# A change to a kernel

A Trainium2 kernel in Tile for eight cores. Each change is traced through the code before it is run; then its result is given, and at the end why.

## The inputs

From the reference program:

~~~python
kernel_name = 'mk_adj_ffn_d2_adj_r2_ffb9df'
~~~

The reference program's inputs, by name, type and shape, before any split over the cores:

~~~text
x: bfloat16 [2048, 128]
adj: bfloat16 [2048, 2048]
L0_gnn_W: bfloat16 [128, 128]
L0_gnn_bias: bfloat16 [128]
L0_gnn_b: bfloat16 [1]
L0_ffn_gate_w: bfloat16 [128, 16]
L0_ffn_gate_b: bfloat16 [16]
L0_ffn_w1: bfloat16 [16, 128, 256]
L0_ffn_w2: bfloat16 [16, 128, 256]
L0_ffn_w3: bfloat16 [16, 256, 128]
L1_gnn_W1: bfloat16 [64, 128]
L1_gnn_W2: bfloat16 [64, 64]
L1_gnn_W3: bfloat16 [64, 128]
L1_gnn_U1: bfloat16 [2, 128, 128]
L1_gnn_U2: bfloat16 [2, 128, 128]
L1_gnn_ln_g: bfloat16 [128]
L1_gnn_ln_b: bfloat16 [128]
L1_ffn_Wr: bfloat16 [128, 8]
L1_ffn_br: bfloat16 [8]
L1_ffn_W1: bfloat16 [8, 128, 256]
L1_ffn_b1: bfloat16 [8, 256]
L1_ffn_W2: bfloat16 [8, 256, 128]
L1_ffn_b2: bfloat16 [8, 128]
L1_ffn_gamma: bfloat16 [128]
L1_ffn_beta: bfloat16 [128]
~~~

## The kernel

This version passes the check below. Parts that the changes do not touch are left out, as marked.

~~~python
import math
from contextlib import ExitStack
import concourse.bass as bass
from concourse import mybir
from concourse.masks import make_identity
F = mybir.ActivationFunctionType
A = mybir.AluOpType
AX = mybir.AxisListType
BF = mybir.dt.bfloat16
F32 = mybir.dt.float32
PSUM = bass.MemoryType.PSUM
GROUPS = [list(range(8))]
NB = 16
ROWS = ("core_a", "core_b", "hbm")
EPS = 1e-5
N_BISECT = 8
RANGE = 2304.0
def input_shard_spec():
    return {"adj": (ROWS, None)}
def kernel(tc, ins, outs):
    nc = tc.nc
    out = outs[0]
    ins = {k: h[tuple(slice(None) for _ in h.shape)] for k, h in ins.items()}
    v, s, g, pe, sy = nc.vector, nc.scalar, nc.gpsimd, nc.tensor, nc.sync
    es = ExitStack()
    with es:
        const = es.enter_context(tc.tile_pool(name="const", bufs=1))
        act = es.enter_context(tc.tile_pool(name="act", bufs=1))
        wk = es.enter_context(tc.tile_pool(name="wk", bufs=2))
        sm = es.enter_context(tc.tile_pool(name="sm", bufs=3))
        s0es = ExitStack()
        es.enter_context(s0es)
        s0 = s0es.enter_context(tc.tile_pool(name="s0", bufs=1))
        pid = sy.partition_id()
        x_all = s0.tile([128, 8, 2, 128], BF, name="x_all")
# ... lines 36 to 38 left out
        x_own = act.tile([128, 2, 128], BF, name="x_own")
# ... lines 40 to 43 left out
        adj = s0.tile([128, 2, 2048], BF, name="adj")
        sy.dma_start(out=adj[:], in_=ins["adj"].rearrange("(p a) j -> p a j", a=2))
        def load(name, shape, ap, eng=sy):
            t = const.tile(shape, BF, name=name)
            eng.dma_start(out=t[:], in_=ap)
            return t
        b0 = load("b0", [128, 1], ins["L0_gnn_b"].partition_broadcast(128))
        W0 = load("W0", [128, 128], ins["L0_gnn_W"])
        bias0 = load("bias0", [128, 128], ins["L0_gnn_bias"].partition_broadcast(128))
        gw = load("gw", [128, 16], ins["L0_ffn_gate_w"])
        gb = load("gb", [1, 16], ins["L0_ffn_gate_b"].unsqueeze(0))
        w1 = load("w1", [128, 16, 256], ins["L0_ffn_w1"].rearrange("e d h -> d e h"))
        w2 = load("w2", [128, 16, 256], ins["L0_ffn_w2"].rearrange("e d h -> d e h"))
# ... lines 57 to 64 left out
        Wr = load("Wr", [128, 8], ins["L1_ffn_Wr"])
        br = load("br", [1, 8], ins["L1_ffn_br"].unsqueeze(0))
        F1 = load("F1", [128, 8, 256], ins["L1_ffn_W1"].rearrange("e d f -> d e f"))
        F2 = load("F2", [128, 8, 2, 128], ins["L1_ffn_W2"].rearrange("e (p q) o -> p e q o", q=2))
# ... lines 69 to 71 left out
        f1r = s0.tile([128, 8, 256], BF, name="f1r")
        sy.dma_start(out=f1r[:], in_=ins["L1_ffn_W1"][:, 0, :].partition_broadcast(128))
        g.tensor_tensor(F1[:], F1[:], f1r[:], A.subtract)
        sy.dma_start(out=F1[0:1], in_=ins["L1_ffn_b1"].unsqueeze(0))
        ident = const.tile([128, 128], BF, name="ident")
        make_identity(nc, ident[:])
        identf = const.tile([128, 128], F32, name="identf")
        v.tensor_copy(identf[:], ident[:])
        ones_row = const.tile([1, 256], BF, name="ones_row")
        v.memset(ones_row[:], 1.0)
        mhalf = const.tile([128, 2], F32, name="mhalf")
        v.memset(mhalf[:], -0.5)
        Ghi = const.tile([128, 128], BF, name="Ghi")
        Glo = const.tile([128, 128], BF, name="Glo")
        WT = const.tile([128, 5, 128], BF, name="WT")
        adjT = act.tile([128, NB, 2, 128], BF, name="adjT")
        x1 = act.tile([128, 2, 128], F32, name="x1")
        x2 = act.tile([128, 2, 128], F32, name="x2")
        x3 = act.tile([128, 2, 128], F32, name="x3")
        def ln_stats(src, n, tag):
            st = sm.tile([128, n, 6], F32, name="st_" + tag)
            mv = sm.tile([128, n, 2], F32, name="mv_" + tag)
            for k in range(n):
                v.bn_stats(st[:, k, :], src[:, k, :])
                v.bn_aggr(mv[:, k, :], st[:, k, :])
            return mv
        def layernorm2(src, dst_fn, tag):
            mv = ln_stats(src, 2, tag)
            ve = sm.tile([128, 2], F32, name="ve_" + tag)
            v.tensor_scalar(ve[:], mv[:, :, 1], EPS, None, A.add)
            rs = sm.tile([128, 2], F32, name="rs_" + tag)
            g.tensor_tensor(rs[:], ve[:], mhalf[:], A.pow)
            for a in range(2):
                v.tensor_scalar(dst_fn(a), src[:, a, :], mv[:, a, 0:1], rs[:, a : a + 1], A.subtract, A.mult)
        with ExitStack() as ph:
            p_tr = ph.enter_context(tc.tile_pool(name="p_tr", bufs=2, space=PSUM))
            p_s = ph.enter_context(tc.tile_pool(name="p_s", bufs=2, space=PSUM))
            p_acc = ph.enter_context(tc.tile_pool(name="p_acc", bufs=1, space=PSUM))
            wk0 = ph.enter_context(tc.tile_pool(name="wk0", bufs=2))
# ... lines 111 to 113 left out
            sdo = sm.tile([128, 2], F32, name="sdo")
            s.activation(sdo[:], mvo[:, :, 1], F.Sqrt, scale=128.0)
            ve = s0.tile([128, NB], F32, name="ve_all")
            v.tensor_scalar(ve[:], mv[:, :, 1], EPS, None, A.add)
            sd = sm.tile([128, 2, NB], F32, name="sd")
            s.activation(sd[:, 1, :], mv[:, :, 1], F.Sqrt, scale=128.0)
            s.activation(sd[:, 0, :], ve[:], F.Sqrt)
            rro = sm.tile([128, 2], F32, name="rro")
            v.reciprocal(rro[:], sdo[:])
            xno = wk.tile([128, 2, 128], BF, name="xno")
            for a in range(2):
                v.tensor_scalar(xno[:, a, :], x_own[:, a, :], mvo[:, a, 0:1], rro[:, a : a + 1], A.subtract, A.mult)
            rr = sm.tile([128, 2, NB], F32, name="rr")
            v.reciprocal(rr[:, 1], sd[:, 1])
            x0W = s0.tile([128, NB, 132], BF, name="x0W")
            g.memset(x0W[:, :, 128:132], 1.0)
            xn = s0.tile([128, NB, 128], BF, name="xn")
# ... lines 131 to 133 left out
            cr = sm.tile([128, NB], F32, name="cr")
            v.tensor_tensor(cr[:], rr[:, 0], sd[:, 1], A.mult)
            b8 = const.tile([128, 1], F32, name="b8")
            v.tensor_scalar(b8[:], b0[:], 0.125, None, A.mult)
            xb1 = wk.tile([128, 2, 128], F32, name="xb1")
            g.tensor_tensor(xb1[:], x_own[:], bias0[:].unsqueeze(1).to_broadcast([128, 2, 128]), A.add)
            adjr = adj[:].rearrange("q c (r p a) -> q c r a p", r=8, a=2)
            for k4 in range(4):
                pt = p_tr.tile([128, 4, 2, 128], BF, name="pt")
# ... lines 143 to 147 left out
            ptw = p_tr.tile([128, 8, 128], BF, name="pt")
# ... lines 149 to 151 left out
            xnT = s0.tile([128, NB, 128], BF, name="xnT")
            xnoT = wk.tile([128, 2, 128], BF, name="xnoT")
            pt = p_tr.tile([128, 4, 2, 128], BF, name="pt")
# ... lines 155 to 157 left out
            o_ps = [p_acc.tile([128, 132], F32, name=f"o_ps{a}") for a in range(2)]
            xno_flat = xnoT[:].rearrange("p a q -> p (a q)")
            for k4 in range(4):
                pt = p_tr.tile([128, 4, 128], BF, name="pt")
# ... lines 162 to 164 left out
                sp = p_s.tile([128, 4, 256], F32, name="sp")
                for kk in range(4):
                    pe.matmul(sp[:, kk, :], lhsT=xnT[:, k4 * 4 + kk, :], rhs=xno_flat, start=True, stop=True)
                th = wk0.tile([128, 4, 256], F32, name="th")
                s.activation(th[:], sp[:], F.Tanh, scale=b8[:, 0:1])
                ex = wk0.tile([128, 4, 256], BF, name="ex")
                s.activation(ex[:], th[:], F.Exp, scale=8.0)
                pw = p_tr.tile([128, 4, 128], F32, name="pt")
# ... lines 173 to 177 left out
                am = wk0.tile([128, 4, 2, 128], BF, name="am")
# ... lines 179 to 191 left out
            for a in range(2):
                rz = sm.tile([128, 1], F32, name="rz")
                v.reciprocal(rz[:], o_ps[a][:, 128:129])
                v.scalar_tensor_tensor(x1[:, a, :], o_ps[a][:, 0:128], rz[:, 0:1], xb1[:, a, :], A.mult, A.add)
            ptw = p_tr.tile([128, 8, 128], BF, name="pt")
# ... lines 197 to 199 left out
            tps = p_tr.tile([64, 128], F32, name="pt")
            pe.matmul(tps[:], lhsT=A2[:], rhs=A3[:], start=True, stop=True)
            Thi = wk.tile([64, 128], BF, name="Thi")
            Tlo = wk.tile([64, 128], BF, name="Tlo")
            v.tensor_copy(Thi[:], tps[:])
            v.tensor_tensor(Tlo[:], tps[:], Thi[:], A.subtract)
            gps = p_tr.tile([128, 128], F32, name="pt")
# ... lines 207 to 211 left out
        with ExitStack() as ph:
            p_h = ph.enter_context(tc.tile_pool(name="p_h", bufs=2, space=PSUM))
            p_m = ph.enter_context(tc.tile_pool(name="p_m", bufs=2, space=PSUM))
            p_o = ph.enter_context(tc.tile_pool(name="p_o", bufs=1, space=PSUM))
            wk1 = ph.enter_context(tc.tile_pool(name="wk1", bufs=3))
            lg = p_m.tile([128, 2, 16], F32, name="m")
# ... lines 218 to 221 left out
            xl = wk.tile([128, 2, 128], BF, name="xl")
            layernorm2(x1, lambda a: xl[:, a, :], "f0")
            pt = p_m.tile([128, 2, 128], BF, name="m")
            for a in range(2):
                pe.transpose(pt[:, a, :], xl[:, a, :], ident[:])
            xlT = act.tile([128, 256], BF, name="xlT")
            v.tensor_copy(xlT[:], pt[:].rearrange("p a q -> p (a q)"))
            m8 = sm.tile([128, 2, 8], F32, name="gm8")
# ... lines 230 to 233 left out
            gd = sm.tile([128, 2], F32, name="gd")
            v.tensor_tensor(gd[:], m8[:, :, 0], m8[:, :, 1], A.subtract)
            gt = sm.tile([128, 2], F32, name="gt")
            s.activation(gt[:], gd[:], F.Tanh, scale=0.5)
            g2 = sm.tile([128, 2], F32, name="g2")
            v.tensor_scalar(g2[:], gt[:], -0.5, 0.5, A.mult, A.add)
            DA = sm.tile([128, 2, 16], F32, name="DA")
            DB = sm.tile([128, 2, 16], F32, name="DB")
            D = wk.tile([128, 2, 16], BF, name="D")
            for a in range(2):
                v.tensor_scalar(DB[:, a, :], lg[:, a, :], m8[:, a, 0:1], gt[:, a : a + 1], A.is_ge, A.mult)
            for a in range(2):
                v.tensor_scalar(DA[:, a, :], lg[:, a, :], m8[:, a, 1:2], g2[:, a : a + 1], A.is_ge, A.mult)
            v.tensor_tensor(D[:], DA[:], DB[:], A.add)
            po = p_o.tile([128, 2, 128], F32, name="po")
            def expert_out(e, hd):
                for a in range(2):
                    for q in range(2):
                        pe.matmul(
                            po[:, a, :], lhsT=hd[:, q, a * 128 : a * 128 + 128], rhs=w3[:, e, q, :],
                            start=(e == 0 and q == 0 and a == 0), stop=(e == 15 and q == 1 and a == 1),
                        )
            pend = []
            for e2 in range(8):
                dps = p_m.tile([128, 2, 256], F32, name="m")
                for ee in range(2):
                    e = 2 * e2 + ee
                    for a in range(2):
                        pe.matmul(
                            dps[:, ee, a * 128 : a * 128 + 128],
                            lhsT=D[:, a, e : e + 1].to_broadcast([128, 128]), rhs=ident[:], start=True, stop=True,
                        )
                Db = wk1.tile([128, 2, 256], BF, name="Db")
                s.copy(Db[:], dps[:])
                xs = wk1.tile([128, 2, 256], BF, name="xs")
                v.tensor_tensor(xs[:], Db[:], xlT[:].unsqueeze(1).to_broadcast([128, 2, 256]), A.mult)
                for ee in range(2):
                    e = 2 * e2 + ee
                    h1 = p_h.tile([128, 2, 256], F32, name="h1")
                    h2 = p_h.tile([128, 2, 256], F32, name="h2")
                    for q in range(2):
                        pe.matmul(h1[:, q, :], lhsT=w1[:, e, q::2], rhs=xlT[:], start=True, stop=True)
                    for q in range(2):
                        pe.matmul(h2[:, q, :], lhsT=w2[:, e, q::2], rhs=xs[:, ee, :], start=True, stop=True)
                    sl = wk1.tile([128, 2, 256], BF, name="sl")
                    s.activation(sl[:], h1[:], F.Silu)
                    hd = wk1.tile([128, 2, 256], BF, name="hd")
                    v.tensor_tensor(hd[:], h2[:], sl[:], A.mult)
                    pend.append((e, hd))
                    if len(pend) > 1:
                        expert_out(*pend.pop(0))
            expert_out(*pend.pop(0))
            junk = sm.tile([128, 1], F32, name="junk0")
            s.activation(junk[:], sl[:, 0, 0:1], F.Exp)
            for a in range(2):
                v.tensor_tensor(x2[:, a, :], po[:, a, :], x1[:, a, :], A.add)
        with ExitStack() as ph:
            p_f = ph.enter_context(tc.tile_pool(name="p_f", bufs=2, space=PSUM))
            s2 = ph.enter_context(tc.tile_pool(name="s2", bufs=1))
            def send(cc, n, dst, src):
                inc = cc.remote_dma_broadcast_einops(dst, src, remote_sem=cc.sems[n], repeat="R p c -> S p R c")
                cc.wait_inc(cc.sems[n], inc, acquire=[dst])
            def transpose_own(src, dst, copy):
                pt = p_f.tile([128, 2, 128], BF, name="pf")
                for a in range(2):
                    pe.transpose(pt[:, a, :], src[:, a, 0:128], ident[:])
                copy(dst[:], pt[:].rearrange("p a q -> p (a q)"))
            zero8 = const.tile([128, 8], F32, name="zero8")
            v.memset(zero8[:], 0.0)
            Xo = [act.tile([128, 264], BF, name=f"Xo{k}") for k in range(2)]
            Xfo = [act.tile([128, 264], BF, name=f"Xfo{k}") for k in range(2)]
            XoT = [act.tile([128, 256], BF, name=f"XoT{k}") for k in range(2)]
            XfT = [act.tile([128, 256], BF, name=f"XfT{k}") for k in range(2)]
            Xg0 = s2.tile([128, 8, 264], BF, name="Xg0")
            Xfg = s2.tile([128, 8, 264], BF, name="Xfg")
            XTg = [s2.tile([128, 2, 8, 128], BF, name=f"XTg{k}") for k in range(2)]
            XU = s2.tile([128, NB, 132], BF, name="XU")
            hh0 = s2.tile([128, 2, 128], F32, name="hh0")
            hh = s2.tile([128, 2, 128], F32, name="hh")
            def r3(t):
                return t[:].rearrange("p (a c) -> p a c", a=2)
            for t in Xo[:1] + Xfo[:1]:
                g.memset(r3(t)[:, :, 128:132], 1.0)
            g.memset(XU[:, :, 128:132], 1.0)
            layernorm2(x2, lambda a: r3(Xo[0])[:, a, 0:128], "g")
            PTs = [s2.tile([128, 256], BF, name=f"PT{k}") for k in range(2)]
            def flip(step, a):
                pt = p_f.tile([128, 128], BF, name="pf")
                pe.transpose(pt[:], r3(Xo[step])[:, a, 0:128], ident[:])
                v.tensor_copy(XoT[step][:, a * 128 : a * 128 + 128], pt[:])
            def project(step, a):
                c = slice(a * 128, a * 128 + 128)
                pp = p_f.tile([128, 128], F32, name="pf")
                pe.matmul(pp[:], lhsT=Ghi[:], rhs=XoT[step][:, c], start=True, stop=False)
                pe.matmul(pp[:], lhsT=Glo[:], rhs=XoT[step][:, c], start=False, stop=True)
                v.tensor_copy(PTs[step][:, c], pp[:])
            rdeg = act.tile([128, 2], F32, name="rdeg")
            def propagate_f(step, src_g, src_own):
                sg = src_g[:].rearrange("p r (a c) -> p (r a) c", a=2)
                so = r3(src_own)
                pf = {}
                def piece(a, k4):
                    def run():
                        if k4 == 0:
                            pf[a] = p_f.tile([128, 132], F32, name="pf")
                            pe.matmul(pf[a][:, 0:129], lhsT=ident[:], rhs=so[:, a, 0:129], start=True, stop=False)
                        for k in range(4 * k4, 4 * k4 + 4):
                            pe.matmul(pf[a][:, 0:129], lhsT=adjT[:, k, a, :], rhs=sg[:, k, 0:129], start=False, stop=(k == NB - 1))
                        if k4 == 3:
                            if step == 0:
                                v.reciprocal(rdeg[:, a : a + 1], pf[a][:, 128:129])
                            s.activation(r3(Xfo[step])[:, a, 0:128], pf[a][:, 0:128], F.Copy, scale=rdeg[:, a : a + 1])
                    return run
                return [piece(a, k4) for a in range(2) for k4 in range(4)] + [
                    lambda: transpose_own(r3(Xfo[step]), XfT[step], s.copy)
                ]
            def attention(step, xg, finale, early, pe_fill):
                xt = XTg[step][:].rearrange("d a r c -> d (a r c)")
                PT = PTs[step]
                ET = s2.tile([128, 2, NB, 128], BF, name="ET")
                Es = [s2.tile([128, 2048], BF, name=f"E{a}") for a in range(2)]
                Z, T, t8, t, e8s = ([None, None] for _ in range(5))
                fill = []
                with tc.tile_pool(name=f"p_S{step}", bufs=3, space=PSUM, reuse_waits="tile") as p_S:
                    for a in range(2):
                        m24 = sm.tile([128, 24], F32, name=f"m24{a}")
                        parts = []
                        for h in range(2):
                            c0 = h * 1024
                            if a == 0 or h == 0:
                                parts.append((p_S.tile([128, 1024], F32, name="S"), c0, 1024))
                            else:
                                parts += [(p_f.tile([128, 512], F32, name="pf"), c0 + 512 * q, 512) for q in range(2)]
                        for n, (sp, c0, w) in enumerate(parts):
                            for q in range(0, w, 512):
                                pe.matmul(sp[:, q : q + 512], lhsT=PT[:, a * 128 : a * 128 + 128], rhs=xt[:, c0 + q : c0 + q + 512], start=True, stop=True)
                            v.max(m24[:, n * 8 : n * 8 + 8], sp[:])
                        m8 = sm.tile([128, 8], F32, name=f"m8{a}")
                        v.max(m8[:], m24[:, 0 : 8 * len(parts)])
                        nm = sm.tile([128, 1], F32, name=f"nm{a}")
                        v.tensor_scalar(nm[:], m8[:, 0:1], -1.0, None, A.mult)
                        zz = sm.tile([128, 3], F32, name=f"zz{a}")
                        e8s[a] = sm.tile([128, 8], BF, name=f"e8{a}")
                        for n, (sp, c0, w) in enumerate(parts):
                            s.activation(Es[a][:, c0 : c0 + w], sp[:], F.Exp, bias=nm[:, 0:1], accum_out=zz[:, n : n + 1])
                        s.activation(e8s[a][:], m8[:], F.Exp, bias=nm[:, 0:1])
                        Z[a] = sm.tile([128, 1], F32, name=f"Z{a}")
                        v.tensor_reduce(Z[a][:], zz[:, 0 : len(parts)], AX.X, A.add)
                        t[a] = sm.tile([128, 1], F32, name=f"t{a}")
                        v.tensor_scalar(t[a][:], Z[a][:], 0.1 / 2048 * math.sqrt(RANGE), None, A.mult)
                        T[a] = sm.tile([128, 1], F32, name=f"T{a}")
                        v.tensor_scalar(T[a][:], Z[a][:], 0.9, None, A.mult)
                        t8[a] = sm.tile([128, 1], F32, name=f"t8{a}")
                        fill += eight_boundary(a, e8s[a], T[a], t8[a])
                    early(e8s[1])
                    for a in range(2):
                        for h in range(2):
                            pt = p_S.tile([128, 8, 128], BF, name="S")
                            for kk in range(8):
                                k = h * 8 + kk
                                pe.transpose(pt[:, kk, :], Es[a][:, k * 128 : k * 128 + 128], ident[:])
                            if a == 0 or h == 0:
                                v.tensor_copy(ET[:, a, h * 8 : h * 8 + 8, :], pt[:])
                            else:
                                s.copy(ET[:, a, h * 8 : h * 8 + 8, :], pt[:])
                with tc.tile_pool(name=f"p_B{step}", bufs=2, space=PSUM, reuse_waits="tile") as p_B:
                    def spread(tb):
                        pb = p_B.tile([128, 8, 128], BF, name="tb")
                        pe.transpose(pb[:, 0, :], tb[:, 0:1].to_broadcast([128, 128]), ident[:])
                        return pb
                    Tb, dgs, Ms, acc, mts, dns = {}, {}, {}, {}, {}, {}
                    def begin(a):
                        tb = sm.tile([128, 1], BF, name=f"tb{a}")
                        v.tensor_copy(tb[:], t[a][:])
                        Tb[a] = spread(tb)
                    def probe(a, b0, b1):
                        if b0 == 0:
                            Ms[a] = wk.tile([128, NB, 128], BF, name=f"M{a}")
                            dgs[a] = p_B.tile([128, 128], F32, name="m")
                        v.tensor_tensor(
                            Ms[a][:, b0:b1, :], ET[:, a, b0:b1, :],
                            Tb[a][:, 0, :].unsqueeze(1).to_broadcast([128, b1 - b0, 128]), A.is_gt,
                        )
                        for b in range(b0, b1):
                            pe.matmul(dgs[a][:], lhsT=Ms[a][:, b, :], rhs=ET[:, a, b, :], start=(b == 0), stop=(b == NB - 1))
                    def finish(a, k):
                        r = RANGE ** (0.5 ** (k + 2))
                        last = k + 1 == N_BISECT
                        Fk = sm.tile([128, 1], F32, name=f"Fk{a}")
                        up = sm.tile([128, 1], F32, name=f"up{a}")
                        told = t[a]
                        def mass():
                            dummy = wk.tile([128, 128], BF, name="dummy")
                            v.scalar_tensor_tensor(dummy[:], dgs[a][:], 1.0, ident[:], A.mult, A.mult, accum_out=Fk[:])
                            if last:
                                c = RANGE ** -(0.5 ** (N_BISECT + 1)) * (1.0 - 2.0**-8)
                                v.tensor_scalar(told[:], told[:], c, None, A.mult)
                        def decide():
                            v.tensor_scalar(up[:], Fk[:], T[a][:, 0:1], r - 1.0 / r, A.is_ge, A.mult)
                        def move():
                            if not last:
                                tb = sm.tile([128, 1], BF, name=f"tb{a}")
                                v.scalar_tensor_tensor(tb[:], up[:], 1.0 / r, told[:], A.add, A.mult)
                                Tb[a] = spread(tb)
                            t[a] = sm.tile([128, 1], F32, name=f"t{a}")
                            v.scalar_tensor_tensor(t[a][:], up[:], 1.0 / r, told[:], A.add, A.mult)
                        return [mass, decide, move]
                    def mask(a):
                        th = sm.tile([128, 1], F32, name=f"th{a}")
                        Mi = wk.tile([128, 2048], BF, name=f"M{a}")
                        mts[a] = []
                        def half(h):
                            c = slice(h * 1024, h * 1024 + 1024)
                            v.tensor_scalar(Mi[:, c], Es[a][:, c], th[:, 0:1], None, A.is_gt)
                            mt = p_B.tile([128, 8, 128], BF, name="mt" if a == 0 else "tb")
                            for kk in range(8):
                                k = h * 8 + kk
                                pe.transpose(mt[:, kk, :], Mi[:, k * 128 : k * 128 + 128], ident[:])
                            mts[a].append(mt)
# ... lines 453 to 457 left out
                    def apply(a, b0, b1):
                        if b0 == 0:
                            acc[a] = p_B.tile([128, 132], F32, name="m")
                        AT = wk.tile([128, 8, 128], BF, name="AT")
                        h = b0 // 8
                        n = b1 - b0
                        v.tensor_tensor(AT[:, 0:n], mts[a][h][:, b0 - 8 * h : b1 - 8 * h], ET[:, a, b0:b1, :], A.mult)
                        for k in range(b0, b1):
                            pe.matmul(acc[a][:, 0:129], lhsT=AT[:, k - b0, :], rhs=xg(k), start=(k == 0), stop=(k == NB - 1))
                    def close(a):
                        dn = sm.tile([128, 1], F32, name=f"dn{a}")
                        return [
                            lambda: v.scalar_tensor_tensor(dn[:], Z[a][:], 1e-12, acc[a][:, 128:129], A.mult, A.max),
                            lambda: v.reciprocal(dn[:], dn[:]),
                        ] + finale(a, acc[a], dn)
                    def run(*lists):
                        for n in range(max(map(len, lists))):
                            for one in lists:
                                if n < len(one):
                                    one[n]()
                    L = N_BISECT - 1
# ... lines 479 to 481 left out
                    with tc.manual_schedule(engines={mybir.EngineType.PE, mybir.EngineType.DVE}):
                        begin(0)
                        for n, (a, k) in enumerate(seq):
# ... lines 485 to 487 left out
                            if prev and prev[0] == a:
                                run(finish(*prev), fill[:2])
                                del fill[:2]
                                prev = None
                            if prev:
                                two = fill[:2]
                                del fill[:2]
                                c = 10 if two else 9
                                probe(a, 0, c)
                                run(finish(*prev), two or [lambda: probe(a, 9, 11)])
                                probe(a, 10 if two else 11, 16)
                            else:
                                probe(a, 0, 8)
                                probe(a, 8, 16)
                            for one in pe_fill.get(n, ()):
                                one()
                        m0 = mask(0)
                        m0[0]()
# ... lines 506 to 510 left out
                        f1[2]()
                        apply(0, 0, 8)
                        probe(1, 0, 8)
                        apply(0, 8, 16)
                        probe(1, 8, 16)
                        f1, c0 = finish(1, L) + mask(1), close(0)
                        run(f1[:3], c0[:3])
                        f1[3]()
                        f1[4]()
                        run(c0[3:], f1[5:])
                        apply(1, 0, 8)
                        apply(1, 8, 12)
                        apply(1, 12, 16)
                        run(close(1))
                assert not fill
            def eight_boundary(a, e8, T, t8):
                ef = sm.tile([128, 8], F32, name=f"ef{a}")
                cs = sm.tile([128, 8], F32, name=f"cs{a}")
                pre = sm.tile([128, 8], F32, name=f"pre{a}")
                done = sm.tile([128, 1], F32, name=f"done{a}")
                return [
                    lambda: v.tensor_copy(ef[:], e8[:]),
                    lambda: v.tensor_tensor_scan(cs[:], ef[:], zero8[:], 0.0, A.add, A.add),
                    lambda: v.tensor_tensor(pre[:], cs[:], ef[:], A.subtract),
                    lambda: v.tensor_scalar(done[:], cs[:, 7:8], T[:, 0:1], 1.0 - 2.0**-8, A.is_ge, A.mult),
                    lambda: v.tensor_scalar(pre[:], pre[:], T[:, 0:1], 4.0, A.is_ge, A.mult),
                    lambda: v.tensor_tensor(pre[:], pre[:], ef[:], A.add),
                    lambda: v.tensor_reduce(t8[:], pre[:], AX.X, A.min),
                    lambda: v.tensor_tensor(t8[:], t8[:], done[:], A.mult),
                ]
            for a in range(2):
                flip(0, a)
            with tc.collective(
                replica_groups=GROUPS, shared_outs=[XTg[0][:, 0], XTg[0][:, 1], Xg0[:]], sems=3
            ) as cc:
                send(cc, 0, XTg[0][:, 0], XoT[0][:, 0:128])
                send(cc, 1, XTg[0][:, 1], XoT[0][:, 128:256])
                send(cc, 2, Xg0[:], Xo[0][:])
            for a in range(2):
                project(0, a)
            def send_f():
                with tc.collective(replica_groups=GROUPS, shared_outs=[Xfg[:]], sems=1) as cc:
                    send(cc, 0, Xfg[:], Xfo[0][:])
                ccx.append(next_es.enter_context(tc.collective(
                    replica_groups=GROUPS, shared_outs=[XTg[1][:, 0], XTg[1][:, 1]], sems=2
                )))
            ccx = []
            next_es = ExitStack()
            def store_next(a, acc, dn):
                def put():
                    v.tensor_scalar(r3(Xo[1])[:, a, 0:128], acc[:, 0:128], dn[:, 0:1], None, A.mult)
                def turn():
                    flip(1, a)
                    send(ccx[0], a, XTg[1][:, a], XoT[1][:, a * 128 : a * 128 + 128])
                return [put, turn, lambda: project(1, a)]
            pe_fill = {n + 1: [piece] for n, piece in enumerate(propagate_f(0, Xg0, Xo[0]))}
            pe_fill[9].append(send_f)
            with next_es:
                attention(0, lambda k: Xg0[:, k % 8, (k // 8) * 132 : (k // 8) * 132 + 129], store_next, lambda _: None, pe_fill)
            hx = hh[:]
            def store_h(a, acc, dn):
                return [
                    lambda: v.scalar_tensor_tensor(hx[:, a, :], acc[:, 0:128], dn[:, 0:1], hh0[:, a, :], A.mult, A.add)
                ]
            def xu_group(q):
                def run():
                    px = p_f.tile([128, 4, 128], F32, name="pf")
                    for kk in range(4):
                        k = 4 * q + kk
                        pe.matmul(px[:, kk, :], lhsT=XTg[1][:, k // 8, k % 8, :], rhs=WT[:, 4, :], start=True, stop=True)
                    s.copy(XU[:, 4 * q : 4 * q + 4, 0:128], px[:])
                return run
            def early_terms(a):
                def run():
                    pz = p_f.tile([128, 128], F32, name="pf")
                    terms = [(XfT[0], 1), (XoT[1], 3), (XfT[1], 2)]
                    for n, (t, w) in enumerate(terms):
                        pe.matmul(pz[:], lhsT=t[:, a * 128 : a * 128 + 128], rhs=WT[:, w, :], start=(n == 0), stop=(n == 2))
                    v.tensor_tensor(hh0[:, a, :], pz[:], r3(Xo[0])[:, a, 0:128], A.add)
                return run
            pe_fill = {n + 1: [piece] for n, piece in enumerate(propagate_f(1, Xfg, Xfo[0]))}
            for q in range(4):
                pe_fill[10 + q] = [xu_group(q)]
            pe_fill[12].append(early_terms(0))
            pe_fill[13].append(early_terms(1))
            def early1(last_exp):
                junk = sm.tile([128, 8], F32, name="junk")
                s.activation(junk[:], last_exp[:], F.Gelu)
            attention(1, lambda k: XU[:, k, 0:129], store_h, early1, pe_fill)
            x2b = wk.tile([128, 2, 128], F32, name="x2b")
            g.tensor_tensor(x2b[:], x2[:], lnb[:].unsqueeze(1).to_broadcast([128, 2, 128]), A.add)
            def affine_norm(src, gain, rest, dst_fn, tag):
                for a in range(2):
                    st = sm.tile([128, 6], F32, name=f"st{a}")
                    mv = sm.tile([128, 2], F32, name=f"mv{a}")
                    v.bn_stats(st[:], src[:, a, :])
                    v.bn_aggr(mv[:], st[:])
                    rs = sm.tile([128, 1], F32, name=f"rs{a}")
                    v.tensor_scalar(rs[:], mv[:, 1:2], EPS, None, A.add)
                    g.tensor_tensor(rs[:], rs[:], mhalf[:, 0:1], A.pow)
                    cg = wk.tile([128, 128], F32, name="cg")
                    v.scalar_tensor_tensor(cg[:], src[:, a, :], mv[:, 0:1], gain, A.subtract, A.mult)
                    v.scalar_tensor_tensor(dst_fn(a), cg[:], rs[:, 0:1], rest[:, a, :], A.mult, A.add)
            affine_norm(hh, lng[:], x2b, lambda a: x3[:, a, :], "h")
        with ExitStack() as ph:
            p_h = ph.enter_context(tc.tile_pool(name="p_h3", bufs=4, space=PSUM))
            p_m = ph.enter_context(tc.tile_pool(name="p_m3", bufs=2, space=PSUM))
            p_y = ph.enter_context(tc.tile_pool(name="p_y", bufs=1, space=PSUM))
            s3 = ph.enter_context(tc.tile_pool(name="s3", bufs=1))
            Wrf = const.tile([128, 8], F32, name="Wrf")
            v.tensor_scalar(Wrf[:], Wr[:], 1.0 / 2048, None, A.mult)
            brf = const.tile([1, 8], F32, name="brf")
            v.tensor_copy(brf[:], br[:])
            ones_f = const.tile([1, 128], F32, name="ones_f")
            v.memset(ones_f[:], 1.0)
            tie = const.tile([128, 8], F32, name="tie")
            for e in range(8):
                g.memset(tie[:, e : e + 1], -3e-8 * e)
            xr = s3.tile([128, 2, 128], F32, name="xr")
            X4 = s3.tile([128, 2, 128], BF, name="X4")
            g.memset(X4[:, :, 0:1], 1.0)
            pm = p_m.tile([128, 1], F32, name="m")
            for a in range(2):
                st = sm.tile([128, 6], F32, name=f"st{a}")
                mv = sm.tile([128, 2], F32, name=f"mv{a}")
                v.bn_stats(st[:], x3[:, a, :])
                v.bn_aggr(mv[:], st[:])
                rs = sm.tile([128, 1], F32, name=f"rs{a}")
                v.tensor_scalar(rs[:], mv[:, 1:2], EPS, None, A.add)
                g.tensor_tensor(rs[:], rs[:], mhalf[:, 0:1], A.pow)
                nmu = sm.tile([128, 1], F32, name=f"nmu{a}")
# ... lines 642 to 646 left out
            cm = s3.tile([128, 1], F32, name="cm")
            v.tensor_copy(cm[:], pm[:])
            cmg = s3.tile([128, 8, 1], F32, name="cmg")
            with tc.collective(replica_groups=GROUPS, shared_outs=[cmg[:]], sems=1) as cc:
                (recv,) = cc.sems
                inc = cc.remote_dma_broadcast_einops(cmg[:], cm[:], remote_sem=recv, repeat="R p c -> S p R c")
                cc.wait_inc(recv, inc, acquire=[cmg[:]])
            pt = p_m.tile([128, 2, 128], BF, name="m")
            for a in range(2):
                pe.transpose(pt[:, a, :], X4[:, a, :], ident[:])
            X4T = s3.tile([128, 256], BF, name="X4T")
            v.tensor_copy(X4T[:], pt[:].rearrange("p a q -> p (a q)"))
            x3b = s3.tile([128, 2, 128], F32, name="x3b")
            g.tensor_tensor(x3b[:], x3[:], bet[:].unsqueeze(1).to_broadcast([128, 2, 128]), A.add)
            def exp_of(u, scale, tag):
                th = sm.tile([128, 8], F32, name="th" + tag)
                s.activation(th[:], u, F.Tanh, scale=scale)
                den = sm.tile([128, 8], F32, name="den" + tag)
                v.tensor_scalar(den[:], th[:], -1.0, 1.0, A.mult, A.add)
                v.reciprocal(den[:], den[:])
                ex = sm.tile([128, 8], F32, name="ex" + tag)
                su = sm.tile([128, 1], F32, name="su" + tag)
                v.scalar_tensor_tensor(ex[:], th[:], 1.0, den[:], A.add, A.mult, accum_out=su[:])
                v.reciprocal(su[:], su[:])
                return ex, su
            hg = s3.tile([128, 8, 2, 256], BF, name="hg")
            def hidden(e):
                h1 = p_h.tile([128, 2, 256], F32, name="h")
                for q in range(2):
                    pe.matmul(h1[:, q, :], lhsT=F1[:, e, q::2], rhs=X4T[:], start=True, stop=True)
                s.activation(hg[:, e, :, :], h1[:], F.Gelu)
            cmean = sm.tile([128, 1], F32, name="cmean")
            u = sm.tile([128, 8], F32, name="u")
            rw = sm.tile([128, 8], F32, name="rw")
            key = sm.tile([128, 8], F32, name="key")
            k8 = sm.tile([128, 8], F32, name="k8")
            mx = sm.tile([128, 8], F32, name="mx")
            CAP = 320.0 / 2048
            with tc.manual_schedule(engines={mybir.EngineType.PE, mybir.EngineType.Activation}):
                pl = p_m.tile([128, 8], F32, name="m")
# ... lines 687 to 697 left out
                top = sm.tile([128, 1], F32, name="top")
                v.tensor_scalar(top[:], su[:], CAP, None, A.min)
                u2 = sm.tile([128, 8], F32, name="u2")
# ... lines 701 to 706 left out
                u3 = sm.tile([128, 8], F32, name="u3")
# ... lines 708 to 710 left out
                for n in range(6):
                    warm = p_h.tile([128, 512], F32, name="h")
                    pe.matmul(warm[:], lhsT=ident[:], rhs=hg[:, 6, :, :].rearrange("p q t -> p (q t)"), start=True, stop=True)
                ex, _ = exp_of(u3[:], 0.5, "3")
            w8 = s3.tile([128, 8], F32, name="w8")
            sw = s3.tile([128, 1], F32, name="sw")
            v.scalar_tensor_tensor(w8[:], key[:], k8[:, 1:2], ex[:], A.is_ge, A.mult, accum_out=sw[:])
            F2s = s3.tile([128, 8, 2, 128], BF, name="F2s")
# ... lines 719 to 724 left out
            pw = p_m.tile([8, 128], F32, name="m")
            pe.transpose(pw[:], w8[:], identf[:])
            w8T = sm.tile([8, 128], BF, name="w8T")
            v.tensor_copy(w8T[:], pw[:])
            yo = s3.tile([128, 2, 128], F32, name="yo")
            pys = [p_y.tile([128, 128], F32, name=f"py{a}") for a in range(2)]
# ... lines 731 to 737 left out
            fin = s3.tile([128, 256], BF, name="fin")
            affine_norm(yo, gam[:], x3b, lambda a: fin[:, a * 128 : a * 128 + 128], "y")
            fing = s3.tile([128, 8, 256], BF, name="fing")
            with tc.collective(replica_groups=GROUPS, shared_outs=[fing[:]], sems=1) as cc:
                (recv,) = cc.sems
                inc = cc.remote_dma_broadcast_einops(fing[:], fin[:], remote_sem=recv, repeat="R p c -> S p R c")
                cc.wait_inc(recv, inc, acquire=[fing[:]])
            sy.dma_start(
                out=out[:, :].rearrange("(r p a) d -> p r (a d)", r=8, a=2), in_=fing[:]
            )
~~~

## The check

Each version is built for the chip and then run in the instruction-level simulator with its race detector on. The run must end, and the outputs must be finite and agree with the reference within bounds. A version can fail by a data race, a semaphore race, a deadlock, NaN or inf, wrong values, a read of memory that it has not written, or a refusal by the build. The simulator fills memory that was never written with NaN and refuses most reads of bytes that still belong to an earlier tile. Tile gives a tile its slot at its first write; tiles of one tag take their slots in the order in which the code first writes them, while other ready work may be reordered; a deadlock over slots is found when the kernel is built. The race detector takes semaphore waits and drains, with what follows from them, as order. Queue order serves between TensorE's matmuls and transposes, except in the row-tile case below; on another engine it does not order a compute instruction's write after an earlier compute instruction's read, whatever the distance. It also counts as data races, when nothing orders them, two engines on one PSUM bank and 32-partition quadrant, reads included; two matmuls from different row tiles of one tiling mode into one bank and quadrant; and two Pool instructions in which different Q7 cores both read or both write the same 16 partitions, the cores being counted from each operand's start partition. A wait on an engine's compute instruction covers its earlier compute instructions. Most reads of SBUF or PSUM bytes last written under another tensor's name are refused, padding included.

## Change 1, to the kernel above

~~~diff
--- before.py
+++ after.py
@@ -15,6 +15,8 @@
 EPS = 1e-5
 N_BISECT = 8
 RANGE = 2304.0
+N_FINE = 10
+RANGE_FINE = 20800.0
 def input_shard_spec():
     return {"adj": (ROWS, None)}
 def kernel(tc, ins, outs):
@@ -298,6 +300,8 @@
                 for a in range(2):
                     pe.transpose(pt[:, a, :], src[:, a, 0:128], ident[:])
                 copy(dst[:], pt[:].rearrange("p a q -> p (a q)"))
+            ones_col = const.tile([128, 1], BF, name="ones_col")
+            v.memset(ones_col[:], 1.0)
             zero8 = const.tile([128, 8], F32, name="zero8")
             v.memset(zero8[:], 0.0)
             Xo = [act.tile([128, 264], BF, name=f"Xo{k}") for k in range(2)]
@@ -347,6 +351,152 @@
                 return [piece(a, k4) for a in range(2) for k4 in range(4)] + [
                     lambda: transpose_own(r3(Xfo[step]), XfT[step], s.copy)
                 ]
+            def attention_sharp(step, xg, finale, side_work, last_work):
+                xt = XTg[step][:].rearrange("d a r c -> d (a r c)")
+                PT = PTs[step]
+                ET = s2.tile([128, 2, NB, 128], BF, name="ET")
+                Es = [s2.tile([128, 2048], BF, name=f"E{a}") for a in range(2)]
+                Z, T, ce, nm, zz, t, tfb, cands, parts = ([None, None] for _ in range(9))
+                flag = sm.tile([1, 1], mybir.dt.int32, name="flag")
+                dve = {mybir.EngineType.DVE}
+                def run(*lists):
+                    for n in range(max(map(len, lists))):
+                        for one in lists:
+                            if n < len(one):
+                                one[n]()
+                def mass(vals, thr, out_):
+                    w = math.prod(vals.shape[1:])
+                    dummy = wk.tile([128, w], BF, name="M0" if w > 128 else "dummy")
+                    v.scalar_tensor_tensor(dummy[:], vals, thr, vals, A.is_gt, A.mult, accum_out=out_)
+                def bisect(a, vals, k, out_=None, tag=""):
+                    n_steps = N_FINE
+                    r = RANGE_FINE ** (0.5 ** (k + 2))
+                    c = RANGE_FINE ** -(0.5 ** (n_steps + 1)) * (1.0 - 2.0**-8) if k + 1 == n_steps else 1.0
+                    Fk = sm.tile([128, 1], F32, name=f"Fk{a}{tag}")
+                    up = sm.tile([128, 1], F32, name=f"up{a}{tag}")
+                    def first():
+                        if k == 0:
+                            t[a] = sm.tile([128, 1], F32, name=f"t{a}{tag}")
+                            v.tensor_scalar(t[a][:], Z[a][:], 0.1 / 2048 * math.sqrt(RANGE_FINE) * (1.0 - 2.0**-9), None, A.mult)
+                        mass(vals, t[a][:, 0:1], Fk[:])
+                    def move():
+                        told = t[a]
+                        t[a] = sm.tile([128, 1], F32, name=f"t{a}{tag}") if out_ is None else out_
+                        v.scalar_tensor_tensor(t[a][:], up[:], c / r, told[:], A.add, A.mult)
+                    return [
+                        first,
+                        lambda: v.tensor_scalar(up[:], Fk[:], T[a][:, 0:1], c * (r - 1.0 / r), A.is_ge, A.mult),
+                        move,
+                    ]
+                def check(a, fb):
+                    v8 = sm.tile([128, 1], F32, name=f"v8{a}")
+                    F8 = sm.tile([128, 1], F32, name=f"F8{a}")
+                    bad = sm.tile([128, 1], BF, name=f"bad{a}")
+                    def count():
+                        v.tensor_tensor(bad[:], F8[:], T[a][:], A.is_lt)
+                        pe.matmul(fb[:], lhsT=bad[:], rhs=ones_col[:], start=(a == 0), stop=(a == 1))
+                    return [
+                        lambda: v.tensor_reduce(v8[:], ce[a][:, :, 7], AX.X, A.max),
+                        lambda: mass(cands[a], v8[:, 0:1], F8[:]),
+                        count,
+                    ]
+                lead = 4
+                with tc.tile_pool(name=f"p_S{step}", bufs=3, space=PSUM, reuse_waits="tile") as p_S:
+                    with tc.manual_schedule(engines={mybir.EngineType.DVE, mybir.EngineType.Activation}):
+                        for a in range(2):
+                            c32 = sm.tile([128, NB, 8], F32, name=f"c32{a}")
+                            tfb[a] = sm.tile([128, 1], F32, name=f"tfb{a}")
+                            parts[a] = []
+                            for h in range(2):
+                                c0 = h * 1024
+                                if a == 0 or h == 0:
+                                    parts[a].append((p_S.tile([128, 1024], F32, name="S"), c0, 1024))
+                                else:
+                                    parts[a] += [(p_f.tile([128, 512], F32, name="pf"), c0 + 512 * q, 512) for q in range(2)]
+                            for sp, c0, w in parts[a]:
+                                for q in range(0, w, 512):
+                                    pe.matmul(sp[:, q : q + 512], lhsT=PT[:, a * 128 : a * 128 + 128], rhs=xt[:, c0 + q : c0 + q + 512], start=True, stop=True)
+                                for q in range(0, w, 128):
+                                    v.max(c32[:, (c0 + q) // 128, :], sp[:, q : q + 128])
+                            nm[a] = sm.tile([128, 1], F32, name=f"nm{a}")
+                            v.tensor_reduce(nm[a][:], c32[:, :, 0], AX.X, A.max)
+                            v.memset(tfb[a][:], 0.0)
+                            v.tensor_scalar(nm[a][:], nm[a][:], -1.0, None, A.mult)
+                            ce[a] = sm.tile([128, NB, 8], BF, name=f"ce{a}")
+                            cands[a] = ce[a][:].rearrange("p k e -> p (k e)")
+                            zz[a] = sm.tile([128, 3], F32, name=f"zz{a}")
+                            s.activation(ce[a][:], c32[:], F.Exp, bias=nm[a][:, 0:1])
+                            for n, (sp, c0, w) in enumerate(parts[a]):
+                                s.activation(Es[a][:, c0 : c0 + w], sp[:], F.Exp, bias=nm[a][:, 0:1], accum_out=zz[a][:, n : n + 1])
+                            Z[a] = sm.tile([128, 1], F32, name=f"Z{a}")
+                            T[a] = sm.tile([128, 1], F32, name=f"T{a}")
+                        def totals(a):
+                            return [
+                                lambda: v.tensor_reduce(Z[a][:], zz[a][:, 0 : len(parts[a])], AX.X, A.add),
+                                lambda: v.tensor_scalar(T[a][:], Z[a][:], 0.9, None, A.mult),
+                            ]
+                        fb = p_S.tile([1, 1], F32, name="S")
+                        run(totals(0))
+                        run(bisect(0, cands[0], 0), check(0, fb))
+                        for k in range(1, lead):
+                            run(bisect(0, cands[0], k))
+                        run(totals(1))
+                        run(check(1, fb), bisect(0, cands[0], lead))
+                        v.tensor_copy(flag[:], fb[:])
+                        for a in range(2):
+                            for h in range(2):
+                                pt = p_S.tile([128, 8, 128], BF, name="S")
+                                for kk in range(8):
+                                    k = h * 8 + kk
+                                    pe.transpose(pt[:, kk, :], Es[a][:, k * 128 : k * 128 + 128], ident[:])
+                                s.copy(ET[:, a, h * 8 : h * 8 + 8, :], pt[:])
+                    side_work()
+                rv = nc.values_load(flag[0:1, 0:1], engines=[mybir.EngineType.DVE], min_val=0, max_val=256)
+                with tc.If(rv > 0):
+                    keep = t[0]
+                    for a in range(2):
+                        for k in range(N_FINE):
+                            run(bisect(a, Es[a][:], k, tfb[a] if k + 1 == N_FINE else None, "x"))
+                    t[0], t[1] = keep, None
+                last_work()
+                with tc.tile_pool(name=f"p_B{step}", bufs=2, space=PSUM, reuse_waits="tile") as p_B:
+                    Tb, acc = {}, {}
+                    def threshold(a):
+                        tb = sm.tile([128, 1], BF, name=f"tb{a}")
+                        def spread():
+                            Tb[a] = p_B.tile([128, 8, 128], BF, name="tb")
+                            pe.transpose(Tb[a][:, 0, :], tb[:, 0:1].to_broadcast([128, 128]), ident[:])
+                        return [lambda: v.tensor_tensor(tb[:], t[a][:], tfb[a][:], A.max), spread]
+                    def apply(a, b0, b1):
+                        n = b1 - b0
+                        M = wk.tile([128, 8, 128], BF, name="Mt")
+                        AT = wk.tile([128, 8, 128], BF, name="AT")
+                        def cut():
+                            if b0 == 0:
+                                acc[a] = p_B.tile([128, 132], F32, name="m")
+                            v.tensor_tensor(M[:, 0:n], ET[:, a, b0:b1], Tb[a][:, 0, :].unsqueeze(1).to_broadcast([128, n, 128]), A.is_gt)
+                        def take():
+                            v.tensor_tensor(AT[:, 0:n], M[:, 0:n], ET[:, a, b0:b1], A.mult)
+                            for k in range(b0, b1):
+                                pe.matmul(acc[a][:, 0:129], lhsT=AT[:, k - b0, :], rhs=xg(k), start=(k == 0), stop=(k == NB - 1))
+                        return [cut, take]
+                    def close(a):
+                        dn = sm.tile([128, 1], F32, name=f"dn{a}")
+                        return [
+                            lambda: v.scalar_tensor_tensor(dn[:], Z[a][:], 1e-12, acc[a][:, 128:129], A.mult, A.max),
+                            lambda: v.reciprocal(dn[:], dn[:]),
+                        ] + finale(a, acc[a], dn)
+                    with tc.manual_schedule(engines={mybir.EngineType.PE, mybir.EngineType.DVE}):
+                        for k in range(lead + 1, N_FINE):
+                            run(bisect(0, cands[0], k), bisect(1, cands[1], k - lead - 1))
+                        rest = [one for k in range(N_FINE - lead - 1, N_FINE) for one in bisect(1, cands[1], k)]
+                        run(rest, threshold(0) + [lambda: None] + apply(0, 0, 4) + apply(0, 4, 8) + apply(0, 8, 12) + apply(0, 12, 16))
+                        c0 = close(0)
+                        run(threshold(1), c0[:2])
+                        run(apply(1, 0, 8), c0[2:])
+                        run(apply(1, 8, 12))
+                        run(apply(1, 12, 16))
+                        run(close(1))
             def attention(step, xg, finale, early, pe_fill):
                 xt = XTg[step][:].rearrange("d a r c -> d (a r c)")
                 PT = PTs[step]
@@ -548,12 +698,6 @@
                 send(cc, 2, Xg0[:], Xo[0][:])
             for a in range(2):
                 project(0, a)
-            def send_f():
-                with tc.collective(replica_groups=GROUPS, shared_outs=[Xfg[:]], sems=1) as cc:
-                    send(cc, 0, Xfg[:], Xfo[0][:])
-                ccx.append(next_es.enter_context(tc.collective(
-                    replica_groups=GROUPS, shared_outs=[XTg[1][:, 0], XTg[1][:, 1]], sems=2
-                )))
             ccx = []
             next_es = ExitStack()
             def store_next(a, acc, dn):
@@ -563,10 +707,19 @@
                     flip(1, a)
                     send(ccx[0], a, XTg[1][:, a], XoT[1][:, a * 128 : a * 128 + 128])
                 return [put, turn, lambda: project(1, a)]
-            pe_fill = {n + 1: [piece] for n, piece in enumerate(propagate_f(0, Xg0, Xo[0]))}
-            pe_fill[9].append(send_f)
+            def side_work():
+                for piece in propagate_f(0, Xg0, Xo[0]):
+                    piece()
+                with tc.collective(replica_groups=GROUPS, shared_outs=[Xfg[:]], sems=1) as cc:
+                    send(cc, 0, Xfg[:], Xfo[0][:])
+            def open_next():
+                ccx.append(next_es.enter_context(tc.collective(
+                    replica_groups=GROUPS, shared_outs=[XTg[1][:, 0], XTg[1][:, 1]], sems=2
+                )))
             with next_es:
-                attention(0, lambda k: Xg0[:, k % 8, (k // 8) * 132 : (k // 8) * 132 + 129], store_next, lambda _: None, pe_fill)
+                attention_sharp(
+                    0, lambda k: Xg0[:, k % 8, (k // 8) * 132 : (k // 8) * 132 + 129], store_next, side_work, open_next
+                )
             hx = hh[:]
             def store_h(a, acc, dn):
                 return [
~~~

### Trace

1. Hunks in order.
 - H1: constants `N_FINE = 10`, `RANGE_FINE = 20800.0`.
 - H2: `ones_col` [128,1] BF in `const`, set by a memset.
 - H3: new `attention_sharp`. PSUM: `p_S` tag "S" (3 slots of 2 banks), `p_f` tag "pf" (2 banks), `p_B` tags "tb" and "m". SBUF: `c32`, `ce`, `tfb`, `v8`, `F8`, `bad`, `flag` and "x" tags in `sm`; "Mt", "AT", "dummy", "M0" in `wk`. A register load and a `tc.If` on DVE.
 - H4: `send_f` removed.
 - H5: `side_work` and `open_next` replace it; step 0 calls `attention_sharp`, while step 1 keeps `attention`.

2. H1, arithmetic of the search. The start is `0.1/2048*sqrt(R)*(1-2^-9)` times Z, so the interval runs from about 0.1·Z/2048 up to 0.1·20800/2048 = 1.0156·Z. Elements below the lower end sum to at most 0.1·Z, so the crossing value lies above it. The exponentials are at most 1 and Z is at least about 1, so the top is covered without `eight_boundary`. At k=0, r = R^(1/4); `up` is c(r-1/r) or 0, and adding c/r gives c·r or c/r. At k=9, r = R^(1/2048), and c takes t to the lower end, less 2^-8. Interval width R^(1/1024) is about 1%. Rounding the threshold to bf16 raises it by at most 2^-8, and (1-2^-8)(1+2^-8) < 1, so the crossing element stays above. The old width, R=2304 to the power 1/256, was about 3%. The search is sound.

3. Do the candidates suffice? `v.max(c32[:, (c0 + q) // 128, :], sp[:, q : q + 128])` runs for a=0 with c0=0, q=0..896 (blocks 0..7), then c0=1024 (blocks 8..15); for a=1 the last half is two 512-wide pieces, blocks 8..11 and 12..15. All 16×8 values are written before `tensor_reduce` and the Exp read them. Every element above the largest eighth value is a candidate. `check` sums those above `v8`; if the sum reaches T, the crossing lies among the candidates. If not, `bad` is 1 and the fallback searches all of `Es`. `ce` and `Es` are Exp of the same fp32 score with the same bias, both cast to BF, so the values match. Missing mass can only lower the candidate threshold, so `max(t, tfb)` picks the fallback's up to search width. When it is not taken, `tfb` is 0 from `v.memset(tfb[a][:], 0.0)`. Rows that were good get the same answer from either search.

4. Which k are run, and when? Row block 0: k=0, then 1..3, then `lead`=4 beside `check(1, fb)`, then 5..9. Row block 1: k-5 = 0..4 in that loop, then `rest` has `range(5, 10)`. Ten steps each. `rest` has 15 entries; the other list has 2+1+8 = 11. `threshold(0)` reads `t[0]` only after k=9. `totals(1)` runs before `check(1)` and before `bisect(1, ..., 0)`. The trace-time effect of the `If` on `t` is undone by `t[0], t[1] = keep, None`; `t[1]` is remade at k=0. Inside the `If` the tags are `t{a}x`, so the bytes of `keep` are not reused.

5. Could slots deadlock? Tag "S": tiles a0h0, a0h1, a1h0 fill three slots; `fb` is fourth and needs a0h0 released by its Exp. That Exp needs `nm[0]`, early in DVE order. Then four `pt` tiles follow. The third may need `fb` gone, which is released by `v.tensor_copy(flag[:], fb[:])`; that waits only on the two count matmuls, whose `bad` values come earlier in DVE order. ACT order is ce0, Es0, ce1, Es1, then the four copies; ce1 needs `nm[1]`, which DVE reaches before `totals(0)`. No edge runs backwards. Tag "pf": the two 512-wide tiles follow `project(0, ·)` and are released by the Exps; then `pf[0]`, `pf[1]`, the transpose, and later `flip` and `project`, in that order. No cycle.

6. Is `fb`'s open accumulation disturbed? It spans `start=(a == 0)` to `stop=(a == 1)` with bisection in between. The Trainium skill's PSUM page says a `first_mm` clears bits over a whole bank and the written quadrants. `fb` owns a whole "S" slot until its copy, and the `pt` tiles lie in other slots meanwhile, so no start reaches that bank. Output [1,1] from [128,1] by [128,1] in BF is legal. The sum is an integer of at most 256, inside `max_val=256`.

7. PSUM room: `p_f` 2 + `p_S` 6 = 8 banks; later `p_f` 2 + `p_B` 2+2 = 6. Operands: `cut` has one PSUM input (`Tb`) and one SBUF input, and `take` has only SBUF inputs; the Vector rule of at most one PSUM tensor input holds. `mass` has two SBUF inputs starting at partition 0. SBUF growth is roughly 10 KiB ("Mt" 4 KiB, `c32` 3, `ce` 1.5, small tags); the printed large tiles leave wide room.

8. Does anything order the flag load? `v.tensor_copy(flag...)` writes, `nc.values_load(flag[0:1, 0:1], engines=[DVE])` reads the same tile by its name; dependencies through tile accesses are the framework's to synchronise. Every instruction in the branch is `v.`, so only DVE branches and cores may differ in outcome. Nothing in the branch posts to another core. "M0" there is [128,2048] BF, 4 KiB, the size of the same tag in `attention`; its bytes are only written. `tfb` has a write on both paths. No printed line shows a wait satisfied only in the taken path; how the `If` reconciles semaphores is the framework's part.

9. H5: who fills `Xfo[0]`, `Xfg`, `XfT[0]`, `rdeg`? `side_work` runs all nine pieces in order: piece (0,0)..(0,3) starts and ends `pf[0]`, writes `rdeg[:, 0:1]` and then Copy; likewise a=1; then `transpose_own`. The send of `Xfo[0]` follows in its own collective, which closes before the `If`. `open_next` runs in `last_work`, after the `If` and before `turn` uses `ccx[0]`; `next_es` closes after `attention_sharp`. `c0` has 5 entries: denominators in `c0[:2]`, then put, turn, project beside `apply(1, 0, 8)`. So `XoT[1]` is filled before each send, and both semaphores are used once. The removed waits went with their send and came back with it.

10. Apply by hand: `apply(0, 0, 4)` takes `acc[0]` at its first cut, start at k=0; `apply(0, 12, 16)` stops at k=15. For a=1 the pieces are 0..8, 8..12, 12..16. "Mt" and "AT" alternate over two slots, first written in list order: M, AT, M, AT. `Tb[0]` is spread at n=1 and first cut at n=3, after the empty entry. `ET` is filled by four copies before any cut. Closed by those indices.

11. Weighing: no fault stands on the printed lines. The riskiest new access is the conditional write of `tfb[a]` under a data-dependent DVE branch, closed by the unconditional `v.memset(tfb[a][:], 0.0)` and the `max` in `threshold`. What risk remains lies in the branch's synchronisation, and to a lesser degree in values near the nucleus boundary. The forecast is a pass.

Verdict before the run: it passes the check (chance of passing: 77 in 100).

### Result

The version passed the check.

## Why change 1 passed

A near version deadlocked:

~~~text
concourse.bass_interp.DeadlockException: Deadlock detected!
Tile t0_1156 (needed by I-1153, BassTileConditionalBlock from kernel.py::455) is waiting for a slot of tag 't0' (without tag= or offset=, a tile's tag is its name) of pool 'sm' (bufs=3); only 1 of that tag's slots is held (by t0_1050), but this control-flow block can't start until as many are free as its body uses.
If the tiles on a line above must be live at the same time, raise bufs= for their tag or give some of them another tag.
Core 0, ins I-1308, InstTensorScalarPtr from kernel.py::370 deadlocked waiting for instruction I-1222, InstTensorScalarPtr from kernel.py::370 to start in instruction I-1308
[cut]
~~~

From that version to this one (the hunks that bear on the fault; one other is left out):

~~~diff
--- before.py
+++ after.py
@@ -369,18 +369,18 @@
                     dummy = wk.tile([128, w], BF, name="M0" if w > 128 else "dummy")
                     v.scalar_tensor_tensor(dummy[:], vals, thr, vals, A.is_gt, A.mult, accum_out=out_)
-                def bisect(a, vals, k, out_=None):
+                def bisect(a, vals, k, out_=None, tag=""):
                     n_steps = N_FINE
                     r = RANGE_FINE ** (0.5 ** (k + 2))
                     c = RANGE_FINE ** -(0.5 ** (n_steps + 1)) * (1.0 - 2.0**-8) if k + 1 == n_steps else 1.0
-                    Fk = sm.tile([128, 1], F32, name=f"Fk{a}")
-                    up = sm.tile([128, 1], F32, name=f"up{a}")
+                    Fk = sm.tile([128, 1], F32, name=f"Fk{a}{tag}")
+                    up = sm.tile([128, 1], F32, name=f"up{a}{tag}")
                     def first():
                         if k == 0:
-                            t[a] = sm.tile([128, 1], F32, name=f"t{a}")
+                            t[a] = sm.tile([128, 1], F32, name=f"t{a}{tag}")
                             v.tensor_scalar(t[a][:], Z[a][:], 0.1 / 2048 * math.sqrt(RANGE_FINE) * (1.0 - 2.0**-9), None, A.mult)
                         mass(vals, t[a][:, 0:1], Fk[:])
                     def move():
                         told = t[a]
-                        t[a] = sm.tile([128, 1], F32, name=f"t{a}") if out_ is None else out_
+                        t[a] = sm.tile([128, 1], F32, name=f"t{a}{tag}") if out_ is None else out_
                         v.scalar_tensor_tensor(t[a][:], up[:], c / r, told[:], A.add, A.mult)
                     return [
@@ -457,5 +457,5 @@
                     for a in range(2):
                         for k in range(N_FINE):
-                            run(bisect(a, Es[a][:], k, tfb[a] if k + 1 == N_FINE else None))
+                            run(bisect(a, Es[a][:], k, tfb[a] if k + 1 == N_FINE else None, "x"))
                     t[0], t[1] = keep, None
                 last_work()
~~~

The place most likely to break is the running threshold across `tc.If(rv > 0)`. Before it, `bisect(0, cands[0], k)` for k = 0 to 4 leaves a live `t[0]`; `keep = t[0]` carries it past the block, where k = 5 reads it. The fallback creates ten more such tiles for each row block: one in `first` at k = 0 and nine in `move`, since k = 9 writes `tfb[a]`.

In the near version row block 0's ten shared tag `t0`, which has 3 slots, with the tile in `keep`. The message gives the rule for tag `t0` here: the control-flow block starts only when as many slots are free as its body uses. One was held by `t0_1050`. That is the tile in `keep`, since every earlier tile of the tag has its last read before the block. It cannot be released until after the block, because `k = 5` reads it there. The block waits for that release, and the release waits for the block.

Here the call passes `"x"`, and `name=f"t{a}{tag}"` makes the tag `t0x`. No tile of that tag is live on entry and none is made after the block, so its slots are free. `Fk` and `up` get the suffix too. `tfb[a]`, which crosses the join, is made before the block and only written in it.

On a chip. No chip run of this version is shown, and a pass in the simulator leaves that open.

The trace in hindsight. The forecast was right. Step 4 came closest: it quotes `keep` and finds that "the tags are `t{a}x`". It drew from this only that the bytes of `keep` are not reused; it never counted the ten `t0x` tiles against 3 slots, or asked what the block needs before it can start. Step 5 counted slots for "S" and "pf", but not for `sm` tags across the `If`. Step 11 ranked the write of `tfb[a]` highest, while the near version's run points to the threshold slots.

Step 8 left the branch's synchronisation to the framework, and step 11 kept it as the remaining risk; the pass settles both in the simulator only for the path that the check's inputs take. Whether they take the fallback is not printed.

To carry over. When a conditional block makes tiles of a rotating tag, count the slots its body uses and the tiles of that tag that are live on entry and read after the block. A separate tag inside the block removes the cycle.
